# A change to a kernel

A Trainium2 kernel in raw Bass. Each change is traced through the code before it is run; then its result is given, and at the end why.

## The inputs

From the reference program:

~~~python
kernel_name = 'mk_xattn_ffn_d1_seqx_r8_d83af4'
~~~

The reference program's inputs, by name, type and shape:

~~~text
x: float32 [64, 64, 256]
ctx_2048: float32 [64, 64, 256]
mask_BxS2_ik0: int32 [64, 64]
L0_xattn_Wq: float32 [256, 256]
L0_xattn_bq: float32 [256]
L0_xattn_Wk: float32 [256, 256]
L0_xattn_bk: float32 [256]
L0_xattn_Wv: float32 [256, 256]
L0_xattn_bv: float32 [256]
L0_xattn_Wo: float32 [256, 256]
L0_xattn_bo: float32 [256]
L0_xattn_ln_gamma: float32 [256]
L0_xattn_ln_beta: float32 [256]
L0_xattn_residual_scale: float32 []
L0_ffn_norm_w: float32 [256]
L0_ffn_w_gv: float32 [2048, 256]
L0_ffn_w_out: float32 [256, 1024]
~~~

## The kernel

This version passes the check below. Parts that the changes do not touch are left out, as marked.

~~~python
from contextlib import ExitStack
import numpy as np
import concourse.bass as bass
from concourse import mybir
ALU = mybir.AluOpType
ACT = mybir.ActivationFunctionType
AX = mybir.AxisListType
F32 = mybir.dt.float32
BF16 = mybir.dt.bfloat16
I32 = mybir.dt.int32
P = 128
BATCH, SEQ, D = 64, 64, 256
HEADS, HD = 16, 16
HIDDEN = 1024
TOKENS = BATCH * SEQ
GROUP = 512
GROUPS = TOKENS // GROUP
TILES = GROUP // P
KC = D // P
HC = HIDDEN // P
HPC = HEADS // KC
VS = HD + 1
EPS = 1e-5
QB = 127.0
SCORE_CLIP = 50.0
EXP_HIGH = float(np.exp(np.float64(SCORE_CLIP)))
EXP_LOW = float(np.exp(np.float64(-SCORE_CLIP)))
PROBS_EPS = 1e-8
ROUND = 1.5 * 2.0 ** 23
SCORE_BANK = (0, 1, 2)
WEIGH_BANK = (2, 0, 1, 1)
X_BANK, AV_BANK, Q_BANK, O_BANK, K_BANK, V_BANK = (2, 0), (2, 0), (1, 2), (0, 1), (2, 0), (1, 2)
def nth(step, per_step, i):
    return step * per_step + i + 1
def build_program(nc, x, ctxT, maskT, wqT, wkT, wvT, woT, bqc, bkc, bvc, bo, gamma, beta, rscale,
                  norm_w, wgvT, woutT, ident, out):
    stack = ExitStack()
    with stack:
        def sb(name, shape, dtype=F32):
            return stack.enter_context(nc.sbuf_tensor(name, shape, dtype))
        def sem(name):
            return stack.enter_context(nc.semaphore(name))
# ... lines 43 to 49 left out
        ones = sb("ones", [P, P])
# ... lines 51 to 57 left out
        top_all = sb("top_all", [P, BATCH // 2])
        wsum = sb("wsum", [P, 2])
        wscale = sb("wscale", [P, 2])
        winv = sb("winv", [P, 2])
        c_eps = sb("c_eps", [P, TILES])
        c_roots = sb("c_roots", [P, 3, TILES])
        c_neg = sb("c_neg", [P, TILES])
        c_epsq = sb("c_epsq", [P, TILES])
        c_gv = sb("c_gv", [P, TILES])
        x_t = sb("x_t", [P, TILES, D])
        xb = sb("xb", [P, TILES, D])
        xh = sb("xh", [P, TILES, D])
        stat1 = sb("stat1", [P, TILES, 6])
        mv1 = sb("mv1", [P, TILES, 2])
        ve1 = sb("ve1", [P, TILES])
        rstd1 = sb("rstd1", [P, TILES])
        ctx_t = sb("ctx_t", [P, KC, GROUP])
        xhT = sb("xhT", [P, KC, GROUP])
        qT = sb("qT", [P, KC, GROUP])
        q_bd = sb("q_bd", [P, KC, HPC, GROUP])
        kT = sb("kT", [P, KC, GROUP])
        v_bd = sb("v_bd", [P, TILES, HEADS, 2 * VS])
        probs = sb("probs", [P, HEADS, TILES, SEQ])
        top = sb("top", [P, TILES])
        zr = sb("zr", [P, TILES, 2 * HPC])
        av = sb("av", [P, TILES, 2 * HPC, HD])
# ... lines 84 to 92 left out
        mv3 = sb("mv3", [P, TILES, 2])
        sq3 = sb("sq3", [P, 3, TILES])
        root3 = sb("root3", [P, 3, TILES])
        one_r1 = sb("one_r1", [P, TILES])
        m_r1 = sb("m_r1", [P, TILES])
        neg_m_r1 = sb("neg_m_r1", [P, TILES])
# ... lines 99 to 122 left out
        bank = [stack.enter_context(nc.psum_tensor(f"bank{i}", [P, GROUP], F32)) for i in range(3)]
        gv_ps = stack.enter_context(nc.psum_tensor("gv_ps", [P, 2, 2, GROUP], F32))
        ffn_ps = stack.enter_context(nc.psum_tensor("ffn_ps", [P, GROUP], F32))
        ffn16 = ffn_ps[:, :].bitcast(BF16)
        loaded_proj, loaded_rest, loaded_wffn = sem("loaded_proj"), sem("loaded_rest"), sem("loaded_wffn")
        x_loaded, ctx_loaded = sem("x_loaded"), sem("ctx_loaded")
        chain = sem("chain")
        wsum_ready, wtot_ready, wtern_ready = sem("wsum_ready"), sem("wtot_ready"), sem("wtern_ready")
        bvrep_ready, wobv_ready = sem("bvrep_ready"), sem("wobv_ready")
        pool_set, qbd_zeroed, vbd_set, eye16_ready = sem("pool_set"), sem("qbd_zeroed"), sem("vbd_set"), sem("eye16_ready")
        stats1_done, mv1_done, ve1_done, rstd1_ready = (sem(n) for n in ("stats1_done", "mv1_done", "ve1_done", "rstd1_ready"))
        xb_ready, xh_ready, xT_ready, xT_copied = sem("xb_ready"), sem("xh_ready"), sem("xT_ready"), sem("xT_copied")
        q_ready, q_copied = sem("q_ready"), sem("q_copied")
        q_spread = [sem(f"q_spread{c}") for c in range(KC)]
        k_ready, k_copied = sem("k_ready"), sem("k_copied")
        v_ready, v_copied = sem("v_ready"), sem("v_copied")
        scores_ready, exp_done, top_ready, probs_ready = (sem(n) for n in ("scores_ready", "exp_done", "top_ready", "probs_ready"))
        weighed, zr_ready, av_ready = sem("weighed"), sem("zr_ready"), sem("av_ready")
        avT_ready, avT_copied = sem("avT_ready"), sem("avT_copied")
        o_ready, d_ready, stats2_done, mv2_done = (sem(n) for n in ("o_ready", "d_ready", "stats2_done", "mv2_done"))
        ve2_done, rstd2_ready, dg_ready, x1_ready = (sem(n) for n in ("ve2_done", "rstd2_ready", "dg_ready", "x1_ready"))
        stats3_done, mv3_done, sq3_done, root3_done, norm3_ready = (
            sem(n) for n in ("stats3_done", "mv3_done", "sq3_done", "root3_done", "norm3_ready"))
        z_ready, zmax_ready, zscale_done, cg_ready, floor_done = (
            sem(n) for n in ("z_ready", "zmax_ready", "zscale_done", "cg_ready", "floor_done"))
        zt_ready, z8_ready, z8T_ready, z8T_copied = (sem(n) for n in ("zt_ready", "z8_ready", "z8T_ready", "z8T_copied"))
        res_ready, gv_ready, silu_ready, h_ready = (sem(n) for n in ("res_ready", "gv_ready", "silu_ready", "h_ready"))
        hmax_ready, hscale_done, ht_ready, h8_ready = (sem(n) for n in ("hmax_ready", "hscale_done", "ht_ready", "h8_ready"))
        h8T_ready, h8T_copied, y_ps_ready, y_ready = (sem(n) for n in ("h8T_ready", "h8T_copied", "y_ps_ready", "y_ready"))
        hd_ready, norm1_ready, rs2_ready, c_gv_ready = (sem(n) for n in ("hd_ready", "norm1_ready", "rs2_ready", "c_gv_ready"))
        stored = sem("stored")
        stood_dve, stood_pool = sem("stood_dve"), sem("stood_pool")
        x_v = x.rearrange("(g t p) d -> g p t d", t=TILES, p=P)
        out_v = out.rearrange("(g t p) d -> g p t d", t=TILES, p=P)
        ctx_v = ctxT.rearrange("(c p) (g n) -> p c g n", p=P, n=GROUP)
        N_PROJ, N_REST = 6, 8
        block = stack.enter_context(nc.Block())
        def steps(eng, step):
            step(0, True, False, True)
            with eng.Fori(1, GROUPS - 1) as k:
                step(k, True, True, True)
            step(GROUPS - 1, True, True, False)
            step(GROUPS, False, True, False)
        def starts(k):
            return isinstance(k, int) and k == 0
        @block.sync
        def _(sp):
            def load_x(k):
                sp.dma_start(x_t[:, :, :], x_v[k]).then_inc(x_loaded, 16)
            def load_ctx(k):
                for c in range(KC):
                    sp.dma_start(ctx_t[:, c, :], ctx_v[:, c, k, :]).then_inc(ctx_loaded, 16)
            sp.sem_inc(stored, 16 * TILES)
            load_x(0)
            sp.dma_start(eye[:, :], ident).then_inc(loaded_proj, 16)
            sp.dma_start(w_q[:, :, :], wqT.rearrange("(c p) n -> p c n", p=P)).then_inc(loaded_proj, 16)
            sp.dma_start(bq_c[:, :], bqc).then_inc(loaded_proj, 16)
            sp.dma_start(bk_c[:, :], bkc).then_inc(loaded_proj, 16)
            sp.dma_start(w_k[:, :, :], wkT.rearrange("(c p) n -> p c n", p=P)).then_inc(loaded_proj, 16)
            load_ctx(0)
            sp.dma_start(w_v[:, :, :], wvT.rearrange("(c p) n -> p c n", p=P)).then_inc(loaded_proj, 16)
            sp.dma_start(mask_i[:, :], maskT).then_inc(loaded_rest, 16)
            sp.dma_start(w_o[:, :, :], woT.rearrange("(c p) n -> p c n", p=P)).then_inc(loaded_rest, 16)
            sp.dma_start(bv_c[:, :], bvc).then_inc(loaded_rest, 16)
            for dst, src in ((bo_b, bo), (gamma_b, gamma), (beta_b, beta), (norm_b, norm_w)):
                sp.dma_start(dst[:, :], src.partition_broadcast(P)).then_inc(loaded_rest, 16)
            sp.dma_start(rs[:, :], rscale.partition_broadcast(P)).then_inc(loaded_rest, 16)
            sp.dma_start(wraw[:, :, :], wgvT.rearrange("(c p) n -> p c n", p=P)).then_inc(loaded_wffn, 16)
            sp.dma_start(wraw2[:, :, :], woutT.rearrange("(c p) n -> p c n", p=P)).then_inc(loaded_wffn, 16)
            def spread_q(k, c):
                sp.wait_ge(q_copied, nth(k, KC, c))
                if c == 0 and starts(k):
                    sp.wait_ge(qbd_zeroed, 1)
                elif c == 0:
                    sp.wait_ge(scores_ready, nth(k - 1, 8, 7))
                for h in range(HPC):
                    sp.dma_start(q_bd[HD * h:HD * h + HD, c, h, :],
                                 qT[HD * h:HD * h + HD, c, :]).then_inc(q_spread[c], 16)
            def store(k, t):
                sp.wait_ge(y_ready, nth(k, TILES, t))
                sp.dma_start(out_v[k - 1][:, t, :], y_t[:, t, :]).then_inc(stored, 16)
            def step(k, attend, feed, ahead):
                if ahead:
                    sp.wait_ge(v_ready, nth(k, 2, 1))
                    load_ctx(k + 1)
                    sp.wait_ge(xb_ready, nth(k, 1, 0))
                    load_x(k + 1)
                for t in range(TILES):
                    if ahead and t < KC:
                        spread_q(k + 1, t)
                    if feed:
                        store(k, t)
            for c in range(KC):
                spread_q(0, c)
            steps(sp, step)
            sp.wait_ge(stored, 16 * TILES * (GROUPS + 1))
        @block.gpsimd
        def _(pool):
            def stand():
                pool.sem_inc(stood_pool, 1)
            pool.sem_inc(norm3_ready, 1)
            nc.gpsimd.memset(ones[:, :], 1.0).then_inc(pool_set, 1)
            nc.gpsimd.memset(c_eps[:, :], EPS).then_inc(pool_set, 1)
            nc.gpsimd.memset(c_roots[:, 0:2, :], -0.5).then_inc(pool_set, 1)
            nc.gpsimd.memset(c_roots[:, 2, :], 0.5).then_inc(pool_set, 1)
            nc.gpsimd.memset(c_neg[:, :], -1.0).then_inc(pool_set, 1)
            nc.gpsimd.memset(c_epsq[:, :], EPS / QB).then_inc(pool_set, 1)
            pool.wait_ge(pool_set, 6)
            def ahead_norm(k):
                pool.wait_ge(mv1_done, nth(k, TILES, TILES - 1))
                nc.gpsimd.tensor_tensor(ve1[:, :], mv1[:, :, 1], c_eps[:, :], ALU.add).then_inc(ve1_done, 1)
                pool.wait_ge(ve1_done, nth(k, 1, 0))
                nc.gpsimd.tensor_tensor(rstd1[:, :], ve1[:, :], c_roots[:, 0, :], ALU.pow).then_inc(rstd1_ready, 1)
            def residual(k):
                pool.wait_ge(xh_ready, nth(k, TILES, TILES - 1))
                if not starts(k):
                    pool.wait_ge(x1_ready, nth(k - 1, TILES, TILES - 1))
                for t in range(TILES):
                    ins = nc.gpsimd.tensor_tensor(xb[:, t, :], x_t[:, t, :], beta_b[:, :], ALU.add)
                ins.then_inc(xb_ready, 1)
            def out_norm(k):
                pool.wait_ge(mv2_done, nth(k, TILES, TILES - 1))
                stand()
                nc.gpsimd.tensor_scalar(ve2[:, :], mv2[:, :, 1], rs2[:, 0:1], EPS, ALU.mult, ALU.add).then_inc(ve2_done, 1)
                pool.wait_ge(ve2_done, nth(k, 1, 0))
                nc.gpsimd.tensor_tensor(rstd2[:, :], ve2[:, :], c_roots[:, 0, :], ALU.pow).then_inc(rstd2_ready, 1)
            def feed_norm(k):
                tt = nc.gpsimd.tensor_tensor
                pool.wait_ge(mv3_done, nth(k - 1, TILES, TILES - 1))
                stand()
                nc.gpsimd.tensor_scalar(sq3[:, 0, :], mv3[:, :, 1], 1.0, EPS, ALU.mult, ALU.add).then_inc(sq3_done, 1)
                for i in (1, 2):
                    nc.gpsimd.tensor_scalar(sq3[:, i, :], mv3[:, :, 1], 1.0 + EPS, EPS * EPS, ALU.mult, ALU.add).then_inc(sq3_done, 1)
                pool.wait_ge(sq3_done, nth(k - 1, 3, 2))
                tt(root3[:, :, :], sq3[:, :, :], c_roots[:, :, :], ALU.pow).then_inc(root3_done, 1)
                pool.wait_ge(root3_done, nth(k - 1, 1, 0))
                if not (isinstance(k, int) and k > 1):
                    pool.wait_ge(c_gv_ready, 1)
                tt(z_floor[:, :], root3[:, 2, :], c_epsq[:, :], ALU.mult)
                tt(cs[:, :], root3[:, 1, :], c_gv[:, :], ALU.mult).then_inc(norm3_ready, 1)
                tt(one_r1[:, :], root3[:, 0, :], ones[:, 0:TILES], ALU.add).then_inc(norm1_ready, 1)
                tt(m_r1[:, :], root3[:, 0, :], mv3[:, :, 0], ALU.mult).then_inc(norm1_ready, 1)
                pool.wait_ge(norm1_ready, nth(k - 1, 3, 1))
                tt(neg_m_r1[:, :], m_r1[:, :], c_neg[:, :], ALU.mult).then_inc(norm1_ready, 1)
            ahead_norm(0)
            nc.gpsimd.memset(q_bd[:, :, :, :], 0.0).then_inc(qbd_zeroed, 1)
            nc.gpsimd.memset(v_bd[:, :, :, :], 0.0).then_inc(vbd_set, 1)
            pool.wait_ge(vbd_set, 1)
            for e in range(2):
                nc.gpsimd.memset(v_bd[e * SEQ:(e + 1) * SEQ, :, :, e * VS + HD], 1.0).then_inc(vbd_set, 1)
            pool.wait_ge(vbd_set, 3)
            pool.wait_ge(loaded_rest, 16 * N_REST)
            def step(k, attend, feed, ahead):
                if isinstance(k, int) and k == 0:
                    pool.wait_ge(rs2_ready, 1)
                if feed:
                    feed_norm(k)
                if attend:
                    residual(k)
                if ahead:
                    ahead_norm(k + 1)
                if attend:
                    out_norm(k)
            steps(pool, step)
        @block.tensor
        def _(pe):
            for done, n in ((z8T_ready, 1), (gv_ready, 16), (h8T_ready, TILES), (y_ps_ready, TILES)):
                pe.sem_inc(done, n)
            def output_bias():
                pe.wait_ge(bvrep_ready, 1)
                for c in range(KC):
                    mm = nc.tensor.matmul(ffn_ps[:, 0:D], bv_rep[:, c, :], w_o[:, c, :], start=c == 0, stop=c == KC - 1)
                mm.then_inc(wobv_ready, 1)
            def weight_sums():
                pe.wait_ge(wsum_ready, 2)
                nc.tensor.matmul(ffn_ps[:, 0:2], ones[:, :], wsum[:, :], start=True, stop=True).then_inc(wtot_ready, 1)
            def x_turn(k, c):
                if not starts(k):
                    pe.wait_ge(av_ready, nth(k - 1, TILES, c))
                for t in range(TILES):
                    if c == 0:
                        pe.wait_ge(xh_ready, nth(k, TILES, t))
                    mm = nc.tensor.transpose(bank[X_BANK[c]][:, t * P:(t + 1) * P], xh[:, t, c * P:(c + 1) * P], eye[:, :])
                mm.then_inc(xT_ready, 1)
            def project(c, w, src, where, done):
                for i in range(KC):
                    mm = nc.tensor.matmul(where[:, :], w[:, i, c * P:(c + 1) * P], src[:, i, :], start=i == 0, stop=i == KC - 1)
                mm.then_inc(done, 1)
            def q_project(k, c):
                if c == 0:
                    pe.wait_ge(xT_copied, nth(k, KC, 1))
                if not starts(k) and c == 0:
                    pe.wait_ge(av_ready, nth(k - 1, TILES, 3))
                elif not starts(k):
                    pe.wait_ge(avT_copied, nth(k - 1, 2, 0))
                project(c, w_q, xhT, bank[Q_BANK[c]], q_ready)
            def k_project(k, c):
                if c == 0:
                    pe.wait_ge(ctx_loaded, 16 * KC * (k + 1))
                    pe.wait_ge(q_copied, nth(k, KC, 1))
                elif not starts(k):
                    pe.wait_ge(d_ready, nth(k - 1, TILES, 1))
                project(c, w_k, ctx_t, bank[K_BANK[c]], k_ready)
            def v_project(k, half):
                if half == 1:
                    pe.wait_ge(k_copied, nth(k, KC, 0))
                elif not starts(k):
                    pe.wait_ge(d_ready, nth(k - 1, TILES, 3))
                for j in range(2):
                    t = 2 * half + j
                    for i in range(KC):
                        mm = nc.tensor.matmul(bank[V_BANK[half]][:, j * D:(j + 1) * D], ctx_t[:, i, t * P:(t + 1) * P],
                                              w_v[:, i, :], start=i == 0, stop=i == KC - 1)
                mm.then_inc(v_ready, 1)
# ... lines 337 to 368 left out
            def av_turn(k, half, ahead):
                if ahead:
                    pe.wait_ge(xT_copied, nth(k + 1, KC, half))
                for j in range(2):
                    t = 2 * half + j
                    pe.wait_ge(av_ready, nth(k, TILES, t))
                    for e in range(2):
                        where = bank[AV_BANK[half]][:, j * D:(j + 1) * D].rearrange("p (c e s) -> p e c s", c=KC, e=2)
                        mm = nc.tensor.transpose(where[:, e], av[:, t, e * HPC:(e + 1) * HPC, :].rearrange("p h d -> p (h d)"), eye[:, :])
                mm.then_inc(avT_ready, 1)
            def o_project(k, half, ahead):
                if half == 0:
                    pe.wait_ge(avT_copied, nth(k, 2, 1))
                elif ahead:
                    pe.wait_ge(q_copied, nth(k + 1, KC, 0))
                for j in range(2):
                    t = 2 * half + j
                    for c in range(KC):
                        mm = nc.tensor.matmul(bank[O_BANK[half]][:, j * D:(j + 1) * D], avT[:, t, c, :], w_o[:, c, :],
                                              start=c == 0, stop=c == KC - 1)
                mm.then_inc(o_ready, 1)
            def z_turn(k):
                if isinstance(k, int) and k == 1 or not isinstance(k, int):
                    pe.wait_ge(wtern_ready, 2)
                    pe.wait_ge(eye16_ready, 1)
                pe.wait_ge(y_ready, nth(k - 1, TILES, TILES - 1))
                for c in range(KC):
                    for t in range(TILES):
                        if c == 0:
                            pe.wait_ge(z8_ready, nth(k, TILES, t))
                        mm = nc.tensor.transpose(ffn16[:, c * GROUP + t * P:c * GROUP + (t + 1) * P],
                                                 z8[:, t, c * P:(c + 1) * P], eye16[:, :])
                mm.then_inc(z8T_ready, 1)
            def gate_value(k, t):
                for half in range(2):
                    if t == 0 and half == 0:
                        pe.wait_ge(z8T_copied, nth(k, 1, 0))
                    n = 2 * t + half - 2
                    pe.wait_ge(h_ready, nth(k, 8, n) if n >= 0 else nth(k - 1, 8, 8 + n))
                    for part in (1, 0):
                        at = part * HIDDEN + half * GROUP
                        for i in range(KC):
                            mm = nc.tensor.matmul(gv_ps[:, half, part, :], z8T[:, i, t * P:(t + 1) * P],
                                                  w_gv8[:, i, at:at + GROUP], start=i == 0, stop=i == KC - 1)
                        mm.then_inc(gv_ready, 1)
            def h_turn(k, t):
                pe.wait_ge(h8_ready, nth(k, TILES, t))
                if t > 0:
                    pe.wait_ge(y_ready, nth(k, TILES, t - 1))
                for i in range(HC):
                    mm = nc.tensor.transpose(ffn16[:, i * P:(i + 1) * P], h8[:, t % 2, i * P:(i + 1) * P], eye16[:, :])
                mm.then_inc(h8T_ready, 1)
            def down(k, t):
                pe.wait_ge(h8T_copied, nth(k, TILES, t))
                for i in range(HC):
                    mm = nc.tensor.matmul(ffn_ps[:, 0:D], h8T[:, i, :], w_out8[:, i, :], start=i == 0, stop=i == HC - 1)
                mm.then_inc(y_ps_ready, 1)
            def step(k, attend, feed, ahead):
# ... lines 427 to 469 left out
                    down(k, 2)
                if ahead:
                    v_project(k + 1, 0)
                if feed:
                    h_turn(k, 3)
                if ahead:
                    v_project(k + 1, 1)
                if feed:
                    down(k, 3)
                if starts(k):
                    weight_sums()
            pe.wait_ge(loaded_proj, 16 * N_PROJ)
            for todo in (x_turn, q_project, k_project, v_project):
                for c in range(2):
                    todo(0, c)
            output_bias()
            steps(pe, step)
        @block.scalar
        def _(act):
            act.sem_inc(silu_ready, 8)
            act.sem_inc(ht_ready, TILES)
            act.sem_inc(z8T_copied, 1)
            act.sem_inc(h8T_copied, TILES)
            act.sem_inc(res_ready, TILES)
            act.wait_ge(loaded_proj, 16 * N_PROJ)
            def x_evac(k, c):
                act.wait_ge(xT_ready, nth(k, KC, c))
                if c == 0 and not starts(k):
                    act.wait_ge(q_ready, nth(k - 1, KC, 1))
                nc.scalar.activation(xhT[:, c, :], bank[X_BANK[c]][:, :], ACT.Copy).then_inc(xT_copied, 1)
            def q_evac(k, c):
                act.wait_ge(q_ready, nth(k, KC, c))
                if not starts(k):
                    act.wait_ge(q_spread[c], 16 * HPC * k)
                nc.scalar.activation(qT[:, c, :], bank[Q_BANK[c]][:, :], ACT.Identity, bias=bq_c[:, c:c + 1]).then_inc(q_copied, 1)
            def k_evac(k, c):
                act.wait_ge(k_ready, nth(k, KC, c))
                if c == 0 and not starts(k):
                    act.wait_ge(scores_ready, nth(k - 1, 8, 7))
                nc.scalar.activation(kT[:, c, :], bank[K_BANK[c]][:, :], ACT.Identity, bias=bk_c[:, c:c + 1]).then_inc(k_copied, 1)
            def v_evac(k, half):
                act.wait_ge(v_ready, nth(k, 2, half))
                if half == 0 and not starts(k):
                    act.wait_ge(weighed, nth(k - 1, TILES, 3))
                elif half == 0:
                    act.wait_ge(vbd_set, 3)
                for e in range(2):
                    ins = nc.scalar.activation(
                        v_bd[e * SEQ:(e + 1) * SEQ, 2 * half:2 * half + 2, :, e * VS:e * VS + HD],
                        bank[V_BANK[half]][e * SEQ:(e + 1) * SEQ, :].rearrange("p (j h d) -> p j h d", j=2, d=HD), ACT.Copy)
                ins.then_inc(v_copied, 1)
            def exps(k, u):
                t, c = divmod(u, KC)
                act.wait_ge(scores_ready, nth(k, 8, u))
                if c == 0 and not starts(k):
                    act.wait_ge(weighed, nth(k - 1, TILES, t))
                nc.scalar.activation(probs[:, c * HPC:(c + 1) * HPC, t, :],
                                     bank[SCORE_BANK[u % 3]][:, :].rearrange("p (h s) -> p h s", s=SEQ),
                                     ACT.Exp, scale=HD ** -0.5).then_inc(exp_done, 1)
            def z_evac(k):
                act.wait_ge(z8T_ready, nth(k, 1, 0))
                act.wait_ge(gv_ready, nth(k - 1, 16, 15))
                nc.scalar.activation(z8T[:, :, :].rearrange("p c n -> p (c n)"), ffn16, ACT.Copy).then_inc(z8T_copied, 1)
            def residuals(k):
                act.wait_ge(norm1_ready, nth(k - 1, 3, 2))
                act.wait_ge(y_ready, nth(k - 1, TILES, TILES - 1))
                for t in range(TILES):
                    nc.scalar.activation(res_t[:, t, :], x1[:, t, :], ACT.Identity, scale=one_r1[:, t:t + 1],
                                         bias=neg_m_r1[:, t:t + 1]).then_inc(res_ready, 1)
            def silu(k, t):
                for half in range(2):
                    n = 2 * t + half
                    act.wait_ge(gv_ready, nth(k, 16, 2 * n))
                    if n == 0:
                        act.wait_ge(cg_ready, nth(k, 1, 0))
                    act.wait_ge(h_ready, nth(k, 8, n - 2) if n >= 2 else nth(k - 1, 8, 6 + n))
                    nc.scalar.activation(sg[:, half, :], gv_ps[:, half, 1, :], ACT.Silu, scale=cg[:, t:t + 1]).then_inc(silu_ready, 1)
            def h_quant(k, t):
                act.wait_ge(hscale_done, nth(k, 2 * TILES, 2 * t + 1))
                act.wait_ge(h8_ready, nth(k, TILES, t - 2) if t >= 2 else nth(k - 1, TILES, 2 + t))
                nc.scalar.activation(ht[:, t % 2, :], h_t[:, t % 2, :, :].rearrange("p a b -> p (a b)"), ACT.Copy,
                                     bias=ROUND, scale=hq[:, t % 2:t % 2 + 1]).then_inc(ht_ready, 1)
            def h_evac(k, t):
                act.wait_ge(h8T_ready, nth(k, TILES, t))
                nc.scalar.activation(h8T[:, :, :].rearrange("p c n -> p (c n)"), ffn16, ACT.Copy).then_inc(h8T_copied, 1)
            def av_evac(k, half):
                act.wait_ge(avT_ready, nth(k, 2, half))
                if half == 0 and not starts(k):
                    act.wait_ge(o_ready, nth(k - 1, 2, 1))
                nc.scalar.activation(avT[:, 2 * half:2 * half + 2, :, :].rearrange("p t c n -> p (t c n)"),
                                     bank[AV_BANK[half]][:, :], ACT.Copy).then_inc(avT_copied, 1)
            def step(k, attend, feed, ahead):
                if attend:
                    for u in range(8):
                        exps(k, u)
                if feed:
                    z_evac(k)
                    silu(k, 0)
                    residuals(k)
                    h_quant(k, 0)
                if ahead:
                    x_evac(k + 1, 0)
                    x_evac(k + 1, 1)
                if feed:
                    silu(k, 1)
                if attend:
                    av_evac(k, 0)
                if feed:
                    h_evac(k, 0)
                    h_quant(k, 1)
                    silu(k, 2)
                if attend:
# ... lines 582 to 589 left out
                if feed:
                    h_quant(k, 2)
                if ahead:
                    k_evac(k + 1, 0)
# ... lines 594 to 596 left out
                    k_evac(k + 1, 1)
                if feed:
                    h_quant(k, 3)
                if ahead:
                    v_evac(k + 1, 0)
                if feed:
                    h_evac(k, 3)
                if ahead:
                    v_evac(k + 1, 1)
            for todo in (x_evac, q_evac, k_evac, v_evac):
                for c in range(2):
                    todo(0, c)
            steps(act, step)
        @block.vector
        def _(dve):
            n_chain = 0
            def link(ins):
                nonlocal n_chain
                ins.then_inc(chain, 1)
                n_chain += 1
                dve.wait_ge(chain, n_chain)
            def stand():
                dve.sem_inc(stood_dve, 1)
            def aggregate(k, stat, mv, done, aggregated):
                dve.wait_ge(done, nth(k, TILES, TILES - 1))
                stand()
                for t in range(TILES):
                    nc.vector.bn_aggr(mv[:, t, :], stat[:, t, :]).then_inc(aggregated, 1)
            def ahead_stats(k):
                dve.wait_ge(x_loaded, 16 * (k + 1))
                for t in range(TILES):
                    nc.vector.bn_stats(stat1[:, t, :], x_t[:, t, :]).then_inc(stats1_done, 1)
                aggregate(k, stat1, mv1, stats1_done, mv1_done)
            def ahead_apply(k):
                dve.wait_ge(mv1_done, nth(k, TILES, TILES - 1))
                dve.wait_ge(rstd1_ready, nth(k, 1, 0))
                if not starts(k):
                    dve.wait_ge(xT_ready, nth(k - 1, KC, 1))
                for t in range(TILES):
                    nc.vector.tensor_scalar(xh[:, t, :], x_t[:, t, :], mv1[:, t, 0:1], rstd1[:, t:t + 1],
                                            ALU.subtract, ALU.mult).then_inc(xh_ready, 1)
            def weight_magnitudes():
                dve.wait_ge(loaded_wffn, 32)
                for i, raw in enumerate((wraw, wraw2)):
                    nc.vector.tensor_reduce(wsum[:, i:i + 1], raw[:, :, :], AX.XY, ALU.add,
                                            apply_absolute_value=True).then_inc(wsum_ready, 1)
            def weight_quant():
                dve.wait_ge(wtot_ready, 1)
                for i, n in enumerate((2 * HIDDEN * D, HIDDEN * D)):
                    link(nc.vector.tensor_scalar(wscale[:, i:i + 1], ffn_ps[:, i:i + 1], 1.0 / n, EPS, ALU.mult, ALU.max))
                link(nc.vector.reciprocal(winv[:, :], wscale[:, :]))
                nc.vector.tensor_scalar(c_gv[:, :], ones[:, 0:TILES], wscale[:, 0:1], None, ALU.mult).then_inc(c_gv_ready, 1)
                for raw, to, i in ((wraw, w_gv8, 0), (wraw2, w_out8, 1)):
                    link(nc.vector.tensor_scalar(raw[:, :, :], raw[:, :, :], winv[:, i:i + 1], 1.0, ALU.mult, ALU.min))
                    link(nc.vector.tensor_scalar(raw[:, :, :], raw[:, :, :], -1.0, ROUND, ALU.max, ALU.add))
                    nc.vector.tensor_scalar(to[:, :, :], raw[:, :, :], ROUND, None, ALU.subtract).then_inc(wtern_ready, 1)
            def clip(k):
                nc.vector.tensor_copy(top[:, :], top_all[:, bass.ds(k * TILES, TILES)]).then_inc(top_ready, 1)
                dve.wait_ge(top_ready, nth(k, 1, 0))
                for u in range(8):
                    t, c = divmod(u, KC)
                    dve.wait_ge(exp_done, nth(k, 8, u))
                    p = probs[:, c * HPC:(c + 1) * HPC, t, :]
                    nc.vector.tensor_scalar(p, p, top[:, t:t + 1], EXP_LOW, ALU.min, ALU.max).then_inc(probs_ready, 1)
            def normalise(k, t):
                w = bank[WEIGH_BANK[t]][:, 0:HPC * 2 * VS].rearrange("p (g j) -> p g j", j=VS)
                dve.wait_ge(weighed, nth(k, TILES, t))
                nc.vector.reciprocal(zr[:, t, :], w[:, :, HD]).then_inc(zr_ready, 1)
                dve.wait_ge(zr_ready, nth(k, TILES, t))
                if t == 0 and not starts(k):
                    dve.wait_ge(avT_ready, nth(k - 1, 2, 1))
                nc.vector.scalar_tensor_tensor(
                    out=av[:, t, :, :], in0=w[:, :, 0:HD], scalar=1.0 / (1.0 + PROBS_EPS),
                    in1=zr[:, t, :].unsqueeze(2).broadcast_to([P, 2 * HPC, HD]),
                    op0=ALU.mult, op1=ALU.mult).then_inc(av_ready, 1)
            def attend_out(k):
                for t in range(TILES):
                    dve.wait_ge(o_ready, nth(k, 2, t // 2))
                    nc.vector.tensor_tensor(d_t[:, t, :], bank[O_BANK[t // 2]][:, (t % 2) * D:(t % 2 + 1) * D],
                                            bo_b[:, :], ALU.add).then_inc(d_ready, 1)
            def attend_stats(k):
                for t in range(TILES):
                    dve.wait_ge(d_ready, nth(k, TILES, t))
                    nc.vector.bn_stats(stat2[:, t, :], d_t[:, t, :]).then_inc(stats2_done, 1)
                aggregate(k, stat2, mv2, stats2_done, mv2_done)
                dve.wait_ge(mv2_done, nth(k, TILES, TILES - 1))
                for t in range(TILES):
                    nc.vector.scalar_tensor_tensor(out=dg[:, t, :], in0=d_t[:, t, :], scalar=mv2[:, t, 0:1],
                                                   in1=gamma_b[:, :], op0=ALU.subtract, op1=ALU.mult).then_inc(dg_ready, 1)
            def attend_residual(k):
                dve.wait_ge(rstd2_ready, nth(k, 1, 0))
                dve.wait_ge(xb_ready, nth(k, 1, 0))
                dve.wait_ge(res_ready, nth(k, TILES, TILES - 1))
                for t in range(TILES):
                    dve.wait_ge(dg_ready, nth(k, TILES, t))
                    nc.vector.scalar_tensor_tensor(out=x1[:, t, :], in0=dg[:, t, :], scalar=rstd2[:, t:t + 1],
                                                   in1=xb[:, t, :], op0=ALU.mult, op1=ALU.add).then_inc(x1_ready, 1)
                for t in range(TILES):
                    dve.wait_ge(x1_ready, nth(k, TILES, t))
                    nc.vector.bn_stats(stat3[:, t, :], x1[:, t, :]).then_inc(stats3_done, 1)
                aggregate(k, stat3, mv3, stats3_done, mv3_done)
            def feed_scale(k):
                dve.wait_ge(mv3_done, nth(k, TILES, TILES - 1))
                for t in range(TILES):
                    nc.vector.scalar_tensor_tensor(out=z_t[:, t, :], in0=x1[:, t, :], scalar=mv3[:, t, 0:1],
                                                   in1=norm_b[:, :], op0=ALU.subtract, op1=ALU.mult).then_inc(z_ready, 1)
                for t in range(TILES):
                    dve.wait_ge(z_ready, nth(k, TILES, t))
                    ins = nc.vector.tensor_reduce(zmax[:, t:t + 1], z_t[:, t, :], AX.X, ALU.max, apply_absolute_value=True)
                ins.then_inc(zmax_ready, 1)
            def feed_quant(k):
                dve.wait_ge(norm3_ready, nth(k, 1, 0))
                dve.wait_ge(zmax_ready, nth(k - 1, 1, 0))
                nc.vector.scalar_tensor_tensor(out=zd[:, :], in0=zmax[:, :], scalar=1.0 / QB, in1=z_floor[:, :],
                                               op0=ALU.mult, op1=ALU.max).then_inc(zscale_done, 1)
                dve.wait_ge(zscale_done, nth(k, 2, 0))
                nc.vector.reciprocal(zq[:, :], zd[:, :]).then_inc(zscale_done, 1)
                dve.wait_ge(zscale_done, nth(k, 2, 1))
                for t in range(TILES):
                    nc.vector.tensor_scalar(zt[:, t, :], z_t[:, t, :], zq[:, t:t + 1], ROUND, ALU.mult, ALU.add).then_inc(zt_ready, 1)
                nc.vector.tensor_tensor(cg[:, :], zd[:, :], cs[:, :], ALU.mult).then_inc(cg_ready, 1)
                dve.wait_ge(z8T_ready, nth(k - 1, 1, 0))
                for t in range(TILES):
                    dve.wait_ge(zt_ready, nth(k, TILES, t))
                    nc.vector.tensor_scalar(z8[:, t, :], zt[:, t, :], ROUND, None, ALU.subtract).then_inc(z8_ready, 1)
            def hidden_floor(k):
                dve.wait_ge(cg_ready, nth(k, 1, 0))
                nc.vector.reciprocal(cg_inv[:, :], cg[:, :]).then_inc(floor_done, 1)
                nc.vector.tensor_scalar(cgo[:, :], cg[:, :], wscale[:, 1:2], None, ALU.mult).then_inc(floor_done, 1)
                dve.wait_ge(floor_done, nth(k, 3, 1))
                nc.vector.tensor_scalar(h_floor[:, :], cg_inv[:, :], EPS, None, ALU.mult).then_inc(floor_done, 1)
            def hidden(k, t):
                b = t % 2
                for half in range(2):
                    n = 2 * t + half
                    dve.wait_ge(silu_ready, nth(k, 8, n))
                    dve.wait_ge(gv_ready, nth(k, 16, 2 * n + 1))
                    if half == 0:
                        dve.wait_ge(ht_ready, nth(k, TILES, t - 2) if t >= 2 else nth(k - 1, TILES, 2 + t))
                    nc.vector.tensor_tensor(h_t[:, b, half, :], gv_ps[:, half, 0, :], sg[:, half, :], ALU.mult).then_inc(h_ready, 1)
                dve.wait_ge(h_ready, nth(k, 8, 2 * t + 1))
                nc.vector.tensor_reduce(hmax[:, b:b + 1], h_t[:, b, :, :], AX.XY, ALU.max, apply_absolute_value=True).then_inc(hmax_ready, 1)
                dve.wait_ge(hmax_ready, nth(k, TILES, t))
                if t == 0:
                    dve.wait_ge(floor_done, nth(k, 3, 2))
                c = slice(b, b + 1)
                nc.vector.tensor_scalar(hm[:, c], hmax[:, c], h_floor[:, t:t + 1], 1.0 / QB, ALU.max, ALU.mult).then_inc(hscale_done, 1)
                dve.wait_ge(hscale_done, nth(k, 2 * TILES, 2 * t))
                nc.vector.reciprocal(hq[:, c], hm[:, c]).then_inc(hscale_done, 1)
            def h_round(k, t):
                dve.wait_ge(ht_ready, nth(k, TILES, t))
                dve.wait_ge(h8T_ready, nth(k, TILES, t - 2) if t >= 2 else nth(k - 1, TILES, 2 + t))
                nc.vector.tensor_scalar(h8[:, t % 2, :], ht[:, t % 2, :], ROUND, None, ALU.subtract).then_inc(h8_ready, 1)
                c = slice(t % 2, t % 2 + 1)
                nc.vector.tensor_scalar(hd[:, c], hm[:, c], cgo[:, t:t + 1], None, ALU.mult).then_inc(hd_ready, 1)
            def feed_out(k, t):
                dve.wait_ge(y_ps_ready, nth(k, TILES, t))
                dve.wait_ge(hd_ready, nth(k, TILES, t))
                if t == 0:
                    dve.wait_ge(stored, 16 * TILES * k)
                    dve.wait_ge(res_ready, nth(k, TILES, TILES - 1))
                nc.vector.scalar_tensor_tensor(out=y_t[:, t, :], in0=ffn_ps[:, 0:D], scalar=hd[:, t % 2:t % 2 + 1],
                                               in1=res_t[:, t, :], op0=ALU.mult, op1=ALU.add).then_inc(y_ready, 1)
            def step(k, attend, feed, ahead):
                if feed:
                    feed_quant(k)
                    hidden_floor(k)
                if attend:
                    clip(k)
                if ahead:
                    ahead_stats(k + 1)
                if feed:
                    hidden(k, 0)
                if starts(k):
                    weight_magnitudes()
                if attend:
                    normalise(k, 0)
                    normalise(k, 1)
                if ahead:
                    ahead_apply(k + 1)
                if attend:
                    normalise(k, 2)
                if feed:
                    h_round(k, 0)
                    hidden(k, 1)
                if attend:
                    normalise(k, 3)
                if feed:
                    h_round(k, 1)
                    feed_out(k, 0)
                    hidden(k, 2)
                if attend:
                    attend_out(k)
                if feed:
                    feed_out(k, 1)
                    hidden(k, 3)
                    h_round(k, 2)
                if attend:
                    attend_stats(k)
                if feed:
                    h_round(k, 3)
                    feed_out(k, 2)
                if attend:
                    attend_residual(k)
                if feed:
                    feed_out(k, 3)
                if attend:
                    feed_scale(k)
                if starts(k):
                    weight_quant()
            for done, n in ((h_ready, 8), (hmax_ready, TILES), (hscale_done, 2 * TILES), (h8_ready, TILES),
                            (zscale_done, 2), (zt_ready, TILES), (z8_ready, TILES), (cg_ready, 1), (floor_done, 3),
                            (hd_ready, TILES), (y_ready, TILES)):
                dve.sem_inc(done, n)
            ahead_stats(0)
            ahead_apply(0)
            dve.wait_ge(loaded_rest, 16 * N_REST)
            dve.wait_ge(pool_set, 6)
            link(nc.vector.tensor_scalar(rs[:, :], rs[:, :], 0.0, 0.3, ALU.max, ALU.min))
            nc.vector.tensor_scalar(rs2[:, :], rs[:, :], rs[:, 0:1], None, ALU.mult).then_inc(rs2_ready, 1)
            nc.vector.tensor_scalar(gamma_b[:, :], gamma_b[:, :], rs[:, 0:1], None, ALU.mult).then_inc(chain, 1)
            nc.vector.tensor_scalar(mask_f[:, :], mask_i[:, :], 0.5, None, ALU.is_gt).then_inc(chain, 1)
            n_chain += 2
            dve.wait_ge(chain, n_chain)
            link(nc.vector.tensor_scalar(top_all[:, :], mask_f[:, :], EXP_HIGH - EXP_LOW, EXP_LOW, ALU.mult, ALU.add))
            for c in range(KC):
                ins = nc.vector.tensor_scalar(bv_rep[:, c, :], ones[:, :], bv_c[:, c:c + 1], None, ALU.mult)
            ins.then_inc(bvrep_ready, 1)
            nc.vector.tensor_copy(eye16[:, :], eye[:, :]).then_inc(eye16_ready, 1)
            dve.wait_ge(wobv_ready, 1)
            link(nc.vector.tensor_tensor(bo_b[:, :], ffn_ps[:, 0:D], bo_b[:, :], ALU.add))
            steps(dve, step)
def kernel(x, ctx_2048, mask_BxS2_ik0, L0_xattn_Wq, L0_xattn_bq, L0_xattn_Wk, L0_xattn_bk, L0_xattn_Wv,
           L0_xattn_bv, L0_xattn_Wo, L0_xattn_bo, L0_xattn_ln_gamma, L0_xattn_ln_beta,
           L0_xattn_residual_scale, L0_ffn_norm_w, L0_ffn_w_gv, L0_ffn_w_out):
    import concourse.bacc as bacc
    from concourse.bass_utils import run_bass_kernel_spmd
    def arr(a):
        return np.ascontiguousarray(np.asarray(a))
    def chunks(v):
        return arr(np.asarray(v).reshape(KC, P).T)
# ... lines 838 to 851 left out
    args = [nc.dram_tensor(n, a.shape, mybir.dt.from_np(a.dtype), kind="ExternalInput").ap() for n, a in arrays.items()]
    out = nc.dram_tensor("y_out", (TOKENS, D), F32, kind="ExternalOutput").ap()
# ... lines 854 to 857 left out
~~~

## The check

Each version is built for the chip and then run in the instruction-level simulator with its race detector on. The run must end, and the outputs must be finite and agree with the reference within bounds. A version can fail by a data race, a semaphore race, a deadlock, NaN or inf, wrong values, a read of memory that it has not written, or a refusal by the build. The simulator fills memory that was never written with NaN and refuses most reads of bytes that still belong to an earlier tile.

## Change 1, to the kernel above

~~~diff
--- before.py
+++ after.py
@@ -71,6 +71,8 @@
         mv1 = sb("mv1", [P, TILES, 2])
         ve1 = sb("ve1", [P, TILES])
         rstd1 = sb("rstd1", [P, TILES])
+        m_rstd1 = sb("m_rstd1", [P, TILES])
+        neg_m_rstd1 = sb("neg_m_rstd1", [P, TILES])
         ctx_t = sb("ctx_t", [P, KC, GROUP])
         xhT = sb("xhT", [P, KC, GROUP])
         qT = sb("qT", [P, KC, GROUP])
@@ -130,7 +132,7 @@
         wsum_ready, wtot_ready, wtern_ready = sem("wsum_ready"), sem("wtot_ready"), sem("wtern_ready")
         bvrep_ready, wobv_ready = sem("bvrep_ready"), sem("wobv_ready")
         pool_set, qbd_zeroed, vbd_set, eye16_ready = sem("pool_set"), sem("qbd_zeroed"), sem("vbd_set"), sem("eye16_ready")
-        stats1_done, mv1_done, ve1_done, rstd1_ready = (sem(n) for n in ("stats1_done", "mv1_done", "ve1_done", "rstd1_ready"))
+        stats1_done, mv1_done, ve1_done, rstd1_done = (sem(n) for n in ("stats1_done", "mv1_done", "ve1_done", "rstd1_done"))
         xb_ready, xh_ready, xT_ready, xT_copied = sem("xb_ready"), sem("xh_ready"), sem("xT_ready"), sem("xT_copied")
         q_ready, q_copied = sem("q_ready"), sem("q_copied")
         q_spread = [sem(f"q_spread{c}") for c in range(KC)]
@@ -149,7 +151,8 @@
         res_ready, gv_ready, silu_ready, h_ready = (sem(n) for n in ("res_ready", "gv_ready", "silu_ready", "h_ready"))
         hmax_ready, hscale_done, ht_ready, h8_ready = (sem(n) for n in ("hmax_ready", "hscale_done", "ht_ready", "h8_ready"))
         h8T_ready, h8T_copied, y_ps_ready, y_ready = (sem(n) for n in ("h8T_ready", "h8T_copied", "y_ps_ready", "y_ready"))
-        hd_ready, norm1_ready, rs2_ready, c_gv_ready = (sem(n) for n in ("hd_ready", "norm1_ready", "rs2_ready", "c_gv_ready"))
+        hd_ready, norm1_ready, res_scale_ready, rs2_ready, c_gv_ready = (
+            sem(n) for n in ("hd_ready", "norm1_ready", "res_scale_ready", "rs2_ready", "c_gv_ready"))
         stored = sem("stored")
         stood_dve, stood_pool = sem("stood_dve"), sem("stood_pool")
         x_v = x.rearrange("(g t p) d -> g p t d", t=TILES, p=P)
@@ -232,7 +235,11 @@
                 pool.wait_ge(mv1_done, nth(k, TILES, TILES - 1))
                 nc.gpsimd.tensor_tensor(ve1[:, :], mv1[:, :, 1], c_eps[:, :], ALU.add).then_inc(ve1_done, 1)
                 pool.wait_ge(ve1_done, nth(k, 1, 0))
-                nc.gpsimd.tensor_tensor(rstd1[:, :], ve1[:, :], c_roots[:, 0, :], ALU.pow).then_inc(rstd1_ready, 1)
+                nc.gpsimd.tensor_tensor(rstd1[:, :], ve1[:, :], c_roots[:, 0, :], ALU.pow).then_inc(rstd1_done, 1)
+                pool.wait_ge(rstd1_done, nth(k, 2, 0))
+                nc.gpsimd.tensor_tensor(m_rstd1[:, :], mv1[:, :, 0], rstd1[:, :], ALU.mult).then_inc(rstd1_done, 1)
+                pool.wait_ge(rstd1_done, nth(k, 2, 1))
+                nc.gpsimd.tensor_tensor(neg_m_rstd1[:, :], m_rstd1[:, :], c_neg[:, :], ALU.mult).then_inc(norm1_ready, 1)
             def residual(k):
                 pool.wait_ge(xh_ready, nth(k, TILES, TILES - 1))
                 if not starts(k):
@@ -260,10 +267,10 @@
                     pool.wait_ge(c_gv_ready, 1)
                 tt(z_floor[:, :], root3[:, 2, :], c_epsq[:, :], ALU.mult)
                 tt(cs[:, :], root3[:, 1, :], c_gv[:, :], ALU.mult).then_inc(norm3_ready, 1)
-                tt(one_r1[:, :], root3[:, 0, :], ones[:, 0:TILES], ALU.add).then_inc(norm1_ready, 1)
-                tt(m_r1[:, :], root3[:, 0, :], mv3[:, :, 0], ALU.mult).then_inc(norm1_ready, 1)
-                pool.wait_ge(norm1_ready, nth(k - 1, 3, 1))
-                tt(neg_m_r1[:, :], m_r1[:, :], c_neg[:, :], ALU.mult).then_inc(norm1_ready, 1)
+                tt(one_r1[:, :], root3[:, 0, :], ones[:, 0:TILES], ALU.add).then_inc(res_scale_ready, 1)
+                tt(m_r1[:, :], root3[:, 0, :], mv3[:, :, 0], ALU.mult).then_inc(res_scale_ready, 1)
+                pool.wait_ge(res_scale_ready, nth(k - 1, 3, 1))
+                tt(neg_m_r1[:, :], m_r1[:, :], c_neg[:, :], ALU.mult).then_inc(res_scale_ready, 1)
             ahead_norm(0)
             nc.gpsimd.memset(q_bd[:, :, :, :], 0.0).then_inc(qbd_zeroed, 1)
             nc.gpsimd.memset(v_bd[:, :, :, :], 0.0).then_inc(vbd_set, 1)
@@ -295,7 +302,7 @@
                 mm.then_inc(wobv_ready, 1)
             def weight_sums():
                 pe.wait_ge(wsum_ready, 2)
-                nc.tensor.matmul(ffn_ps[:, 0:2], ones[:, :], wsum[:, :], start=True, stop=True).then_inc(wtot_ready, 1)
+                nc.tensor.matmul(gv_ps[:, 0, 0, 0:2], ones[:, :], wsum[:, :], start=True, stop=True).then_inc(wtot_ready, 1)
             def x_turn(k, c):
                 if not starts(k):
                     pe.wait_ge(av_ready, nth(k - 1, TILES, c))
@@ -476,13 +483,12 @@
                     v_project(k + 1, 1)
                 if feed:
                     down(k, 3)
-                if starts(k):
-                    weight_sums()
             pe.wait_ge(loaded_proj, 16 * N_PROJ)
             for todo in (x_turn, q_project, k_project, v_project):
                 for c in range(2):
                     todo(0, c)
             output_bias()
+            weight_sums()
             steps(pe, step)
         @block.scalar
         def _(act):
@@ -491,7 +497,13 @@
             act.sem_inc(z8T_copied, 1)
             act.sem_inc(h8T_copied, TILES)
             act.sem_inc(res_ready, TILES)
-            act.wait_ge(loaded_proj, 16 * N_PROJ)
+            def x_norm(k):
+                act.wait_ge(norm1_ready, nth(k, 1, 0))
+                if not starts(k):
+                    act.wait_ge(xT_ready, nth(k - 1, KC, 1))
+                for t in range(TILES):
+                    nc.scalar.activation(xh[:, t, :], x_t[:, t, :], ACT.Identity, scale=rstd1[:, t:t + 1],
+                                         bias=neg_m_rstd1[:, t:t + 1]).then_inc(xh_ready, 1)
             def x_evac(k, c):
                 act.wait_ge(xT_ready, nth(k, KC, c))
                 if c == 0 and not starts(k):
@@ -531,7 +543,7 @@
                 act.wait_ge(gv_ready, nth(k - 1, 16, 15))
                 nc.scalar.activation(z8T[:, :, :].rearrange("p c n -> p (c n)"), ffn16, ACT.Copy).then_inc(z8T_copied, 1)
             def residuals(k):
-                act.wait_ge(norm1_ready, nth(k - 1, 3, 2))
+                act.wait_ge(res_scale_ready, nth(k - 1, 3, 2))
                 act.wait_ge(y_ready, nth(k - 1, TILES, TILES - 1))
                 for t in range(TILES):
                     nc.scalar.activation(res_t[:, t, :], x1[:, t, :], ACT.Identity, scale=one_r1[:, t:t + 1],
@@ -565,8 +577,11 @@
                 if feed:
                     z_evac(k)
                     silu(k, 0)
+                if ahead:
+                    x_norm(k + 1)
+                if feed:
+                    h_quant(k, 0)
                     residuals(k)
-                    h_quant(k, 0)
                 if ahead:
                     x_evac(k + 1, 0)
                     x_evac(k + 1, 1)
@@ -603,6 +618,8 @@
                     h_evac(k, 3)
                 if ahead:
                     v_evac(k + 1, 1)
+            x_norm(0)
+            act.wait_ge(loaded_proj, 16 * N_PROJ)
             for todo in (x_evac, q_evac, k_evac, v_evac):
                 for c in range(2):
                     todo(0, c)
@@ -627,14 +644,6 @@
                 for t in range(TILES):
                     nc.vector.bn_stats(stat1[:, t, :], x_t[:, t, :]).then_inc(stats1_done, 1)
                 aggregate(k, stat1, mv1, stats1_done, mv1_done)
-            def ahead_apply(k):
-                dve.wait_ge(mv1_done, nth(k, TILES, TILES - 1))
-                dve.wait_ge(rstd1_ready, nth(k, 1, 0))
-                if not starts(k):
-                    dve.wait_ge(xT_ready, nth(k - 1, KC, 1))
-                for t in range(TILES):
-                    nc.vector.tensor_scalar(xh[:, t, :], x_t[:, t, :], mv1[:, t, 0:1], rstd1[:, t:t + 1],
-                                            ALU.subtract, ALU.mult).then_inc(xh_ready, 1)
             def weight_magnitudes():
                 dve.wait_ge(loaded_wffn, 32)
                 for i, raw in enumerate((wraw, wraw2)):
@@ -643,7 +652,7 @@
             def weight_quant():
                 dve.wait_ge(wtot_ready, 1)
                 for i, n in enumerate((2 * HIDDEN * D, HIDDEN * D)):
-                    link(nc.vector.tensor_scalar(wscale[:, i:i + 1], ffn_ps[:, i:i + 1], 1.0 / n, EPS, ALU.mult, ALU.max))
+                    link(nc.vector.tensor_scalar(wscale[:, i:i + 1], gv_ps[:, 0, 0, i:i + 1], 1.0 / n, EPS, ALU.mult, ALU.max))
                 link(nc.vector.reciprocal(winv[:, :], wscale[:, :]))
                 nc.vector.tensor_scalar(c_gv[:, :], ones[:, 0:TILES], wscale[:, 0:1], None, ALU.mult).then_inc(c_gv_ready, 1)
                 for raw, to, i in ((wraw, w_gv8, 0), (wraw2, w_out8, 1)):
@@ -767,13 +776,9 @@
                     ahead_stats(k + 1)
                 if feed:
                     hidden(k, 0)
-                if starts(k):
-                    weight_magnitudes()
                 if attend:
                     normalise(k, 0)
                     normalise(k, 1)
-                if ahead:
-                    ahead_apply(k + 1)
                 if attend:
                     normalise(k, 2)
                 if feed:
@@ -781,6 +786,8 @@
                     hidden(k, 1)
                 if attend:
                     normalise(k, 3)
+                if starts(k):
+                    weight_quant()
                 if feed:
                     h_round(k, 1)
                     feed_out(k, 0)
@@ -802,14 +809,11 @@
                     feed_out(k, 3)
                 if attend:
                     feed_scale(k)
-                if starts(k):
-                    weight_quant()
             for done, n in ((h_ready, 8), (hmax_ready, TILES), (hscale_done, 2 * TILES), (h8_ready, TILES),
                             (zscale_done, 2), (zt_ready, TILES), (z8_ready, TILES), (cg_ready, 1), (floor_done, 3),
                             (hd_ready, TILES), (y_ready, TILES)):
                 dve.sem_inc(done, n)
             ahead_stats(0)
-            ahead_apply(0)
             dve.wait_ge(loaded_rest, 16 * N_REST)
             dve.wait_ge(pool_set, 6)
             link(nc.vector.tensor_scalar(rs[:, :], rs[:, :], 0.0, 0.3, ALU.max, ALU.min))
@@ -823,6 +827,7 @@
                 ins = nc.vector.tensor_scalar(bv_rep[:, c, :], ones[:, :], bv_c[:, c:c + 1], None, ALU.mult)
             ins.then_inc(bvrep_ready, 1)
             nc.vector.tensor_copy(eye16[:, :], eye[:, :]).then_inc(eye16_ready, 1)
+            weight_magnitudes()
             dve.wait_ge(wobv_ready, 1)
             link(nc.vector.tensor_tensor(bo_b[:, :], ffn_ps[:, 0:D], bo_b[:, :], ALU.add))
             steps(dve, step)
~~~

### Trace

1. Hunks in order.
   - Buffers: new `m_rstd1` and `neg_m_rstd1`, both `[P, TILES]` F32.
   - Semaphores: `rstd1_ready` is replaced by `rstd1_done`; `res_scale_ready` is new.
   - `ahead_norm`: two more Pool products; `rstd1_done` gets 2 increments per group and `norm1_ready` gets 1.
   - `feed_norm`: its three increments and one wait move to `res_scale_ready`.
   - `weight_sums`: the output moves from `ffn_ps[:, 0:2]` to `gv_ps[:, 0, 0, 0:2]`, and the call moves from the end of step 0 to just after `output_bias()`.
   - ScalarE: new `x_norm` writes `xh`; its `loaded_proj` wait moves after `x_norm(0)`; `residuals` uses `res_scale_ready` and goes behind `h_quant(k, 0)`.
   - VectorE: `ahead_apply` is removed; `weight_magnitudes` goes into the prologue; `weight_quant` moves to after `normalise(k, 3)` of step 0 and reads `gv_ps`.

2. Space and names. The buffers add 2 × 16 bytes per partition. One semaphore is added net, and the printed list is under the 256 on the core, of which some are reserved. Every printed use of the old `rstd1_ready` is in a removed line. `norm1_ready` is now used only by `ahead_norm` and `x_norm`.

3. Counts. `ahead_norm(0)`: `rstd1_done` reaches 1, Pool waits `nth(0, 2, 0)` = 1, the product takes it to 2, Pool waits 2, and the negation takes `norm1_ready` to 1. `x_norm(0)` waits 1. For group 4 the values are 9, 10 and 5; for group 7, 15, 16 and 8. Each wait needs all earlier increments, so no other subset can meet it. `res_scale_ready`: `feed_norm(1)` waits 2 and `residuals(1)` waits 3; at k = 8 these are 23 and 24. The third increment is issued only after the wait for the first two. These close.

4. Inputs of `x_norm`. It reads `x_t`, `rstd1` and `neg_m_rstd1`, yet has no wait on `x_loaded`. Is the load ordered before it? VectorE waits `x_loaded`, `bn_stats` increments `stats1_done`, `bn_aggr` increments `mv1_done`, Pool waits all four and its last product increments `norm1_ready`. The chain covers the DMA and both scalars. The `c_neg` read is behind `pool.wait_ge(pool_set, 6)`. Identity with `[P, 1]` scale and bias is a form the Trainium skill gives for ScalarE. The result is x·rstd − mean·rstd, the same normalisation as the removed subtract and multiply.

5. Overwrites of those inputs. Can Pool rewrite `rstd1` or `neg_m_rstd1` for group k+1 while ScalarE still reads group k? In Pool's step, `residual(k)` precedes `ahead_norm(k + 1)` and waits `xh_ready` at `nth(k, TILES, TILES - 1)`, that is 4k+4: all four activations have finished. `m_rstd1` is covered too, as its reader incremented the `norm1_ready` on which those activations waited. The SP reload of `x_t` waits `xb_ready`, whose Pool producer waited the same `xh_ready`.

6. The removed block carried VectorE's waits on `rstd1_ready` and `xT_ready`. Does `bn_aggr` of group k+1 now overwrite `mv1` under Pool's reads? `ahead_stats(k + 1)` waits `x_loaded` at 16(k+2). That load waits `xb_ready` at k+1, from `residual(k)`, which waits the last `xh_ready` of group k, hence `norm1_ready`, hence both Pool reads of `mv1`. The same route orders `stat1`: its `bn_aggr` readers finished before `mv1_done` released Pool. VectorE loses nothing here.

7. `xh` itself. Before group k is written, ScalarE waits `xT_ready` at `nth(k - 1, KC, 1)`: group 1 waits 2, group 4 waits 8. That is the second `x_turn` of the previous group, and TensorE matmuls complete in program order, so every transpose reading `xh` is done.

8. PSUM under an earlier `xh_ready`. Formerly it came after `normalise(k, 1)` in VectorE's order; now it can arrive before. Could `x_turn(k + 1, 0)` hit bank 2 while `normalise(k, 0)` reads it? `pe.wait_ge(av_ready, nth(k - 1, TILES, c))`, called with k+1, waits for tile 0 of group k. `WEIGH_BANK[0]` is 2 and `X_BANK[0]` is 2. For c = 1 it waits tile 1, and both names give bank 0. Explicit waits therefore cover both banks. `q_project` takes bank 1 only after `av_ready` tile 3. The weigh and scores lines are left out, but the diff does not touch them.

9. ScalarE's new order: can it form a cycle? In a middle step: `exps`, `z_evac`, `silu(k, 0)`, `x_norm(k + 1)`, `h_quant(k, 0)`, `residuals(k)`, `x_evac`. `x_norm(k + 1)` needs Pool's `ahead_norm(k + 1)`, which needs VectorE's `ahead_stats(k + 1)`. That stands before `hidden(k, 0)` and after `clip(k)`, which needs only the exps already issued. Its load needs `residual(k)`, which needs group k's `xh` and `x1_ready` of k−1, both from the preceding step. `feed_norm(k)` ahead of it needs `mv3_done` of k−1 and, at k = 1, `c_gv_ready` from step 0. No item after `x_norm` on ScalarE is needed.

10. `h_quant(k, 0)` then needs `hidden(k, 0)`, whose silu inputs are issued. Does VectorE need `residuals(k)` before that? The first `res_ready` wait for it is in `feed_out(k, 0)`, after `hidden(k, 1)`. `hidden(k, 1)` needs `silu(k, 1)`, which stands behind `residuals` and `x_evac`; `x_evac(k + 1)` needs `normalise(k, 0)` and `normalise(k, 1)`, placed before `hidden(k, 1)`. The former `xh_ready` already depended on `silu(k, 0)`, the exps through `clip`, and both normalisations, so TensorE's partly left-out order gets no new dependency that blocks it. Step 8 has no `x_norm`, and step 0 has `exps` then `x_norm(1)`; both run through.

11. Late `residuals(k)` reads `x1`, `one_r1` and `neg_m_r1`. `attend_residual(k)` waits `res_ready` at 4k+4 before overwriting `x1`, and the next `feed_norm` waits the `mv3_done` that follows. `res_t` is rewritten only after `y_ready` of the previous feed group.

12. Prologue. TensorE's `output_bias` waits `bvrep_ready`, issued by VectorE before `weight_magnitudes`. `weight_sums` then waits `wsum_ready` 2. VectorE's only wait inside is `loaded_wffn` 32, and SP issues both loads before any waiting `spread_q`. VectorE's `wobv_ready` is produced before `weight_sums`. `ones` is ready through VectorE's `pool_set` 6. `x_norm(0)` before `loaded_proj` touches no projection weight, and `x_evac(0, 0)` follows that wait. No cycle.

13. Sums in `gv_ps`. The bank is first written by `weight_sums` with `start=True`, and `wtot_ready` orders the VectorE reads. Can `gate_value(1, 0)` overwrite the bank or collide first? Its `h_ready` wait is 7, met by the preset of 8, and does not protect. The `z8T_copied` wait is 2 and the preset is 1; the second increment comes from `z_evac(1)`, after `z_turn(1)`, which waits `wtern_ready` 2. Those come after the linked `wscale` reads. The preset `gv_ready` of 16 is unaffected, since `weight_sums` signals `wtot_ready`.

14. Old bank and moved quantisation. `ffn_ps` is read by the `bo_b` add, linked on `chain`; the next write is `z_turn(1)`, again behind `wtern_ready`. `weight_quant` rewrites `wraw` only after `wtot_ready`, which implies both reductions finished. `n_chain` is counted in emission order, and step 0 is emitted once, so the chain counts remain consecutive. `w_gv8`, `w_out8`, `c_gv` and `wscale` are all finished before group 1 uses them.

15. Weighing. No fault was met. The riskiest new access is the write by `bn_aggr` to `mv1` without VectorE's old wait on Pool; `dve.wait_ge(x_loaded, 16 * (k + 1))` closes it through the load, `xb_ready` and `xh_ready`. Next is the sum in `gv_ps`, closed by `pe.wait_ge(wtern_ready, 2)`. The forecast is a pass; the remaining doubt lies in the left-out step lines.

Verdict before the run: it passes the check (chance of passing: 93 in 100).

### Result

The version passed the check.

## Why change 1 passed

A near version failed with a data race:

~~~text
PsumBankConflict: PSUM bank conflict (core 0): DVE READ(ffn_ps) and the earlier PE WRITE(ffn_ps) both use PSUM bank 7, partitions 0-31, and nothing orders them: the earlier instruction is PE instruction #27 and engine DVE is only synchronized with PE instructions through #26.
Prior Instruction I-424 :  PE Matmult wait:S[wsum_ready]>=2 out=[dt.float32@ffn_ps_set+256:[[512, 128], [1, 2]]] in=[dt.float32@wsum_set:[[2, 128], [1, 2]], dt.float32@ones_set:[[128, 128], [1, 128]]] start_tensor_calc=True stop_tensor_calc=True tile_size=(128, 128) tile_position=(0, 0)  update:S[wtot_ready]++1
[cut]
~~~

From that version to this one:

~~~diff
--- before.py
+++ after.py
@@ -303,5 +303,5 @@
             def weight_sums():
                 pe.wait_ge(wsum_ready, 2)
-                nc.tensor.matmul(ffn_ps[:, D:D + 2], ones[:, :], wsum[:, :], start=True, stop=True).then_inc(wtot_ready, 1)
+                nc.tensor.matmul(gv_ps[:, 0, 0, 0:2], ones[:, :], wsum[:, :], start=True, stop=True).then_inc(wtot_ready, 1)
             def x_turn(k, c):
                 if not starts(k):
@@ -653,5 +653,5 @@
                 dve.wait_ge(wtot_ready, 1)
                 for i, n in enumerate((2 * HIDDEN * D, HIDDEN * D)):
-                    link(nc.vector.tensor_scalar(wscale[:, i:i + 1], ffn_ps[:, D + i:D + i + 1], 1.0 / n, EPS, ALU.mult, ALU.max))
+                    link(nc.vector.tensor_scalar(wscale[:, i:i + 1], gv_ps[:, 0, 0, i:i + 1], 1.0 / n, EPS, ALU.mult, ALU.max))
                 link(nc.vector.reciprocal(winv[:, :], wscale[:, :]))
                 nc.vector.tensor_scalar(c_gv[:, :], ones[:, 0:TILES], wscale[:, 0:1], None, ALU.mult).then_inc(c_gv_ready, 1)
~~~

The change moves `weight_sums()` directly behind `output_bias()`, and VectorE issues `weight_magnitudes()` before `dve.wait_ge(wobv_ready, 1)`. So `wsum_ready` can be met while VectorE's add of `ffn_ps[:, 0:D]` into `bo_b` is still to come, and that add waits only for the last output-bias matmul. TensorE's sums and VectorE's read are unordered.

This version is safe because the sums go to `gv_ps[:, 0, 0, 0:2]`, another bank. Their reader waits `wtot_ready`; the next write there, `gate_value(1, 0)`, follows `wtern_ready` through `z_turn(1)` and `z8T_copied`.

The near version kept the sums in `ffn_ps[:, D:D + 2]`: other columns, same bank. The message names that matmul (I-424, PE #27) and a DVE read synchronised only through #26. The read is the `bo_b` add: the printed prologue puts 26 TensorE transposes and matmuls before the sums, the last being the output-bias matmul that this add waits for, while the quantisation read waits `wtot_ready`.

The deciding rule, in the message and the Trainium skill's PSUM page, is that two engines must be ordered per bank and quadrant; disjoint columns do not help. In the kernel before the change, `weight_magnitudes()` ran in step 0, after the linked `bo_b` add, so `wsum_ready` ordered the sums behind it.

On a chip. No chip run of this version is shown, and a pass in the simulator leaves that open.

The trace in hindsight. The forecast was right. Steps 13 and 14 decided it: the sums now use `gv_ps`, guarded by `wtern_ready`, and the only pending `ffn_ps` read meets no write before `z_turn(1)`. Step 15 ranked the `mv1` overwrite as the riskiest access and the sums second; the near run shows that the bank chosen for the moved sums was the break point. The doubt left on the partly omitted `step` lines is settled for the simulator by the pass; step 10 leaned on those lines, and step 8 on the omitted weigh and scores lines.

To carry over. When a matmul is moved earlier into a PSUM bank that another engine still reads, check that its wait follows that read; a wait on its input does so only if that input is produced after the read, and disjoint columns of one bank give no protection.
